# A change to a kernel

A Trainium2 kernel in Tile for eight cores. Each change is traced through the code before it is run; then its result is given, and at the end why.

## The inputs

From the reference program:

~~~python
kernel_name = 'mk_xattn_ffn_d1_seqx_r4_acd5a2'
~~~

The reference program's inputs, by name, type and shape, before any split over the cores:

~~~text
x: bfloat16 [16, 256, 256]
ctx_1024: bfloat16 [16, 256, 256]
L0_xattn_Wq: bfloat16 [256, 256]
L0_xattn_Wk: bfloat16 [256, 256]
L0_xattn_Wv: bfloat16 [256, 256]
L0_xattn_Wo: bfloat16 [256, 256]
L0_ffn_gate_w: bfloat16 [2, 256]
L0_ffn_w1: bfloat16 [2, 256, 1024]
L0_ffn_b1: bfloat16 [2, 1024]
L0_ffn_w2: bfloat16 [2, 1024, 256]
L0_ffn_b2: bfloat16 [2, 256]
L0_ffn_sw1: bfloat16 [256, 1024]
L0_ffn_sb1: bfloat16 [1024]
L0_ffn_sw2: bfloat16 [1024, 256]
L0_ffn_sb2: bfloat16 [256]
~~~

## The kernel

This version passes the check below.

~~~python
from contextlib import ExitStack
from concourse import mybir
from concourse.masks import make_identity
BF = mybir.dt.bfloat16
F32 = mybir.dt.float32
I32 = mybir.dt.int32
ALU = mybir.AluOpType
ACTF = mybir.ActivationFunctionType
AX = mybir.AxisListType
ET = mybir.EngineType
H = 16
SAFE = 80.0**2 / 16.0
def input_shard_spec():
    c = ("core_a", "core_b", "hbm")
    return {"x": (c, None, None), "ctx_1024": (c, None, None)}
def kernel(tc, ins, outs):
    nc = tc.nc
    x, ctx, out = ins["x"], ins["ctx_1024"], outs[0]
    Wq, Wk, Wv, Wo = (ins["L0_xattn_W" + c] for c in "qkvo")
    V = nc.vector
    S = nc.scalar
    P = nc.gpsimd
    T = nc.tensor
    with (
        tc.sbuf_pool(name="const", bufs=1) as cp,
        tc.sbuf_pool(name="work", bufs=2) as wp,
        tc.sbuf_pool(name="pt", bufs=6) as ptp,
        tc.psum_pool(name="ps", bufs=2) as ps,
        ExitStack() as phase,
    ):
        pools = {}
        xs = cp.tile([128, 2, 2, 256], BF, name="xs")
        cs = cp.tile([128, 2, 2, 256], BF, name="cs")
        wn = [cp.tile([128, 2, 256], BF, name=f"wn{i}") for i in range(4)]
        def ld(eng, dst, src):
            eng.dma_start(out=dst, in_=src)
        def wld(eng, i, w):
            ld(eng, wn[i][:], w.rearrange("(k p) d -> p k d", p=128))
        def xld(eng, dst, src, b):
            ld(eng, dst[:, b], src[b].rearrange("(p s) d -> p s d", s=2))
        wld(nc.sync, 1, Wq)
        wld(nc.scalar, 0, Wk)
        xld(nc.sync, xs, x, 0)
        xld(nc.sync, cs, ctx, 0)
        xld(nc.sync, xs, x, 1)
        wld(nc.sync, 2, Wv)
        xld(nc.sync, cs, ctx, 1)
        wld(nc.sync, 3, Wo)
        rows = cp.tile([28, 128], BF, name="rows")
        b2 = cp.tile([3, 256], BF, name="b2")
        ld(nc.sync, rows[0:16, :], ins["L0_ffn_b1"].rearrange("e (j p) -> (e j) p", p=128))
        ld(nc.sync, rows[16:24, :], ins["L0_ffn_sb1"].rearrange("(j p) -> j p", p=128))
        ld(nc.sync, rows[24:28, :], ins["L0_ffn_gate_w"].rearrange("e (k p) -> (e k) p", p=128))
        ld(nc.sync, b2[0:2, :], ins["L0_ffn_b2"][:, :])
        ld(nc.sync, b2[2:3, :], ins["L0_ffn_sb2"].rearrange("(o d) -> o d", o=1))
        w1 = [cp.tile([128, 2, 1024], BF, name=f"w1_{e}") for e in range(3)]
        w2 = [cp.tile([128, 8, 256], BF, name=f"w2_{e}") for e in range(3)]
        for e in (2, 1, 0):
            src = ins["L0_ffn_sw1"] if e == 2 else ins["L0_ffn_w1"][e]
            ld(nc.sync, w1[e][:], src.rearrange("(k p) h -> p k h", p=128))
        for e in (2, 1, 0):
            src = ins["L0_ffn_sw2"] if e == 2 else ins["L0_ffn_w2"][e]
            ld(nc.sync, w2[e][:], src.rearrange("(j p) d -> p j d", p=128))
        ident = cp.tile([128, 128], BF, name="ident")
        warm = cp.tile([128, 256], BF, name="warm")
        mhalf = cp.tile([128, 2], F32, name="mhalf")
        mult = cp.tile([128, 1], F32, name="mult")
        ones = cp.tile([3, 128], BF, name="ones")
        vbd = [cp.tile([128, 2, H, 68], BF, name=f"vbd{b}") for b in range(2)]
        meo = cp.tile([128, 2], F32, name="meo")
        hind = cp.tile([128, 8], BF, name="hind")
        blk = cp.tile([128, 128], BF, name="blk")
        dia3 = cp.tile([128, 128], BF, name="dia3")
        hindw = cp.tile([128, 2, 8], BF, name="hindw")
        ones128 = cp.tile([128, 1], BF, name="ones128")
        wT = [cp.tile([128, 2, 256], BF, name=f"wT{i}") for i in range(4)]
        x1 = [cp.tile([128, 2, 256], F32, name=f"x1_{b}") for b in range(2)]
        x1b = [cp.tile([128, 2, 256], F32, name=f"x1b_{b}") for b in range(2)]
        ys = [[cp.tile([128, 256], BF, name=f"ys{b}{s}") for s in range(2)] for b in range(2)]
        every = [[cp.tile([128, 8, 256], BF, name=f"every{b}{s}") for s in range(2)] for b in range(2)]
        qT = [[cp.tile([128, 2, 256], BF, name=f"qT{b}{e}") for e in range(2)] for b in range(2)]
        kT = [[cp.tile([128, 2, 256], BF, name=f"kT{b}{e}") for e in range(2)] for b in range(2)]
        cT = [cp.tile([128, 2, 256], BF, name=f"cT{b}") for b in range(2)]
        xT = [cp.tile([128, 2, 256], BF, name=f"xT{b}") for b in range(2)]
        hT = [cp.tile([128, 24, 256], BF, name=f"hT{b}") for b in range(2)]
        ac = [cp.tile([128, 2, 4, 256], BF, name=f"ac{b}") for b in range(2)]
        bias = cp.tile([128, 28], F32, name="bias")
        gd = cp.tile([128, 2], F32, name="gd")
        gw = cp.tile([128, 2, 128], BF, name="gw")
        b2bc = cp.tile([128, 256], F32, name="b2bc")
        def mm(dt=F32):
            return ps.tile([128, 512 if dt == F32 else 1024], dt, tag="mm", name="mm")
        def pvt(dt=F32):
            return pools["at"].tile([128, 512 if dt == F32 else 1024], dt, tag="pv", name="pv")
        def sct(dt=F32):
            return pools["at"].tile([128, 2, 512 if dt == F32 else 1024], dt, tag="sc", name="sc")
        def acopy(out, in_):
            S.activation(out=out, in_=in_, func=ACTF.Copy)
        def vcopy(out, in_):
            V.tensor_copy(out=out, in_=in_)
        def two(t):
            return t.rearrange("p (k f) -> p k f", k=2)
        def weight_T(i, copy, pt):
            pt = two(pt[:, 0:512])
            for ik in range(2):
                for ok in range(2):
                    T.transpose(pt[:, ik, ok * 128 : ok * 128 + 128], wn[i][:, ok, ik * 128 : ik * 128 + 128], ident[:])
            copy(out=wT[i][:], in_=pt)
        def token_T(src, o, copy, pt):
            pt = two(pt[:, 0:512])
            for k in range(2):
                for s in range(2):
                    T.transpose(pt[:, k, s * 128 : s * 128 + 128], src[:, s, k * 128 : k * 128 + 128], ident[:])
            copy(out=o[:], in_=pt)
        def ln_sums(src):
            st = wp.tile([128, 2, 6], F32, name="st")
            for s in range(2):
                V.bn_stats(out=st[:, s], in_=src[:, s])
            return st
        def ln_rstd(st):
            mv = wp.tile([128, 2, 2], F32, name="mv")
            rs = wp.tile([128, 2], F32, name="rs")
            for s in range(2):
                V.bn_aggr(out=mv[:, s], in_=st[:, s])
            V.tensor_scalar(out=rs[:], in0=mv[:, :, 1], scalar1=1e-5, scalar2=None, op0=ALU.add)
            P.tensor_tensor(out=rs[:], in0=rs[:], in1=mhalf[:], op=ALU.pow)
            return mv, rs
        def ln_stats(src):
            return ln_rstd(ln_sums(src))
        def ln_apply(src, mv, rs):
            xn = wp.tile([128, 2, 256], BF, name="xn")
            for s in range(2):
                V.tensor_scalar(
                    out=xn[:, s], in0=src[:, s], scalar1=mv[:, s, 0:1], scalar2=rs[:, s : s + 1],
                    op0=ALU.subtract, op1=ALU.mult,
                )
            return xn
        def proj_T(p, w, src, ot):
            for k in range(2):
                T.matmul(p, lhsT=wT[w][:, k, ot * 128 : ot * 128 + 128], rhs=src[:, k], start=k == 0, stop=k == 1)
        def k_even(b, p, ot):
            V.tensor_scalar(out=kT[b][0][:, ot], in0=p, scalar1=meo[:, 0:1], scalar2=None, op0=ALU.mult)
        def k_odd(b, p, ot):
            S.activation(out=kT[b][1][:, ot], in_=p, func=ACTF.Copy, scale=meo[:, 1:2])
        def key_bounds(b, squares, pn):
            for ot in range(2):
                for s in range(2):
                    for i, sq in enumerate(squares[ot]):
                        T.matmul(
                            pn[:, ot, s], lhsT=sq[:, s * 128 : s * 128 + 128], rhs=hindw[:, ot],
                            start=i == 0, stop=i == len(squares[ot]) - 1,
                        )
            bad = cp.tile([128, 32], BF, name=f"bad{b}")
            V.tensor_scalar(
                out=bad[:], in0=pn.rearrange("p o s h -> p (o s h)"), scalar1=SAFE, scalar2=None, op0=ALU.is_gt
            )
            return bad
        def all_safe(b, bad, pf):
            T.matmul(pf[0:1, 0:32], lhsT=ones128[:], rhs=bad[:], start=True, stop=True)
            good = cp.tile([1, 1], I32, name=f"good{b}")
            nm = cp.tile([1, 1], F32, name=f"nm{b}")
            V.tensor_reduce(out=nm[:], in_=pf[0:1, 0:32], axis=AX.X, op=ALU.max)
            V.tensor_scalar(out=good[:], in0=nm[:], scalar1=0.5, scalar2=None, op0=ALU.is_le)
            return good
        def load_flag(good):
            return nc.values_load(
                good[0:1, 0:1], engines=[ET.PE, ET.DVE], min_val=0, max_val=1,
                skip_runtime_bounds_check_because="is_le gives 0 or 1",
            )
        def values(b, p, copy):
            for s in range(2):
                for k in range(2):
                    T.matmul(p[:, s], lhsT=cT[b][:, k, s * 128 : s * 128 + 128], rhs=wT[2][:, k], start=k == 0, stop=k == 1)
            vs = wp.tile([128, 2, 256], BF, name="vs")
            copy(out=vs[:], in_=p)
            for c in range(4):
                pr_ = slice(32 * c, 32 * c + 32)
                P.tensor_copy(
                    out=vbd[b][pr_, :, :, 16 * c : 16 * c + 16], in_=vs[pr_].rearrange("p s (h d) -> p s h d", d=16)
                )
        def unit(n):
            g, e = n // 2, n % 2
            return g // 2, e, g % 2
        def qk(n, qs, ks):
            ot, e, w = unit(n)
            sc = sct()
            for kt in range(2):
                for i in range(2):
                    r = slice(32 * (2 * w + i), 32 * (2 * w + i) + 32)
                    T.matmul(
                        sc[:, i, kt * 256 : kt * 256 + 256],
                        lhsT=ks[e][r, ot, kt * 128 : kt * 128 + 128], rhs=qs[e][r, ot], start=True, stop=True,
                    )
            return sc
        def ex(sc, p, scale):
            S.activation(out=p[:].rearrange("p i k q -> p i (k q)"), in_=sc[:], func=ACTF.Exp, scale=scale)
        def ptile():
            return ptp.tile([128, 2, 2, 256], BF, name="p")
        def pv(b, m, pts, warmups=0):
            g, s = m // 2, m % 2
            o = pvt()
            for _ in range(warmups):
                T.matmul(o[:, 0:256], lhsT=warm[:, 0:128], rhs=warm[:], start=True, stop=True)
            o = o[:].rearrange("p (h f) -> p h f", h=4)
            for e in range(2):
                for i in range(2):
                    for kt in range(2):
                        T.matmul(
                            o[:, 2 * i + e, 0:68], lhsT=pts[e][:, i, kt, s * 128 : s * 128 + 128],
                            rhs=vbd[b][:, kt, 4 * g + 2 * i + e], start=kt == 0, stop=kt == 1,
                        )
            rr = wp.tile([128, 4, 4], F32, name="rr", bufs=4)
            V.reciprocal(out=rr[:], in_=o[:, :, 64:68])
            V.tensor_tensor(
                out=ac[b][:, s, :, 64 * g : 64 * g + 64].rearrange("p c (h d) -> p h c d", d=16),
                in0=o[:, :, 0:64].rearrange("p h (c d) -> p h c d", d=16),
                in1=rr[:].rearrange("p h (c o) -> p h c o", o=1).to_broadcast([128, 4, 4, 16]),
                op=ALU.mult,
            )
        def shift_by_max(b):
            ind = cp.tile([128, 256], BF, name=f"ind{b}")
            mng = cp.tile([128, 2, 128], BF, name=f"mng{b}")
            rowc = cp.tile([128, 4], F32, name=f"rowc{b}")
            idc = ident[:].rearrange("p (g u d) -> p g u d", g=4, u=2)
            iv = ind[:].rearrange("p (s c q) -> p c s q", s=2, c=4)
            for e in range(2):
                V.memset(ind[:], 0.0)
                for c in range(4):
                    V.tensor_reduce(out=rowc[:, c : c + 1], in_=idc[:, :, 1 - e, c], axis=AX.X, op=ALU.add)
                    V.tensor_scalar(out=iv[:, c], in0=iv[:, c], scalar1=rowc[:, c : c + 1], scalar2=None, op0=ALU.add)
                V.tensor_scalar(out=qT[b][e][:], in0=qT[b][e][:], scalar1=meo[:, e : e + 1], scalar2=None, op0=ALU.mult)
                for s in range(2):
                    for ot in range(2):
                        V.memset(mng[:, ot], 0.0)
                        for g in range(4):
                            r = slice(32 * g, 32 * g + 32)
                            pm = mm()
                            T.matmul(
                                pm[:, 0:256], lhsT=qT[b][e][r, ot, s * 128 : s * 128 + 128], rhs=kT[b][e][r, ot],
                                start=True, stop=True,
                            )
                            c0 = 32 * g + 16 * (1 - e)
                            V.tensor_reduce(
                                out=mng[:, ot, c0 : c0 + 4],
                                in_=pm[:, 0:256].rearrange("p (s c q) -> p c s q", s=2, c=4),
                                axis=AX.XY, op=ALU.max, negate=True,
                            )
                    for ot in range(2):
                        pmt = mm(BF)
                        T.transpose(pmt[:, 0:128], mng[:, ot], ident[:])
                        qs = qT[b][e][:, ot, s * 128 : s * 128 + 128]
                        V.tensor_tensor(out=qs, in0=qs, in1=pmt[:, 0:128], op=ALU.add)
                for ot in range(2):
                    V.tensor_tensor(out=kT[b][e][:, ot], in0=kT[b][e][:, ot], in1=ind[:], op=ALU.add)
        def out_proj(b, aT, po):
            for s in range(2):
                for k in range(2):
                    T.matmul(po[:, s], lhsT=aT[:, k, s * 128 : s * 128 + 128], rhs=wT[3][:, k], start=k == 0, stop=k == 1)
        def gate_split(xT):
            pg = mm()
            for k in range(2):
                T.matmul(pg[:, 0:256], lhsT=gw[:, k], rhs=xT[:, k], start=k == 0, stop=k == 1)
            xe = wp.tile([128, 2, 2, 256], BF, name="xe")
            for k in range(2):
                V.scalar_tensor_tensor(out=xe[:, 1, k], in0=pg[:, 0:256], scalar=0.0, in1=xT[:, k], op0=ALU.is_gt, op1=ALU.mult)
            P.tensor_tensor(out=xe[:, 0], in0=xT[:], in1=xe[:, 1], op=ALU.subtract)
            return [xe[:, 0], xe[:, 1], xT]
        JS = list(range(16, 24)) + list(range(8, 16)) + list(range(0, 8))
        def hidden(b, j, xx, ph, on_act):
            e = j // 8
            for k in range(2):
                T.matmul(ph, lhsT=w1[e][:, k, (j % 8) * 128 : (j % 8) * 128 + 128], rhs=xx[:, k], start=k == 0, stop=k == 1)
            if on_act:
                S.activation(out=hT[b][:, j], in_=ph, func=ACTF.Relu, bias=bias[:, j : j + 1])
            else:
                V.tensor_scalar(out=hT[b][:, j], in0=ph, scalar1=bias[:, j : j + 1], scalar2=0.0, op0=ALU.add, op1=ALU.max)
        def hidden_n(b, n, xx):
            j = JS[n]
            ph = pools["ff"].tile([128, 256], F32, tag="ph", name="ph", bufs=6)
            hidden(b, j, xx[j // 8], ph[:], n % 3 != 2 if b == 0 else n % 2 == 0)
        def ffn_out(b, s):
            py = pools["ff"].tile([128, 256], F32, tag="ph", name="py", bufs=6)
            for n, j in enumerate(JS):
                T.matmul(py[:], lhsT=hT[b][:, j, s * 128 : s * 128 + 128], rhs=w2[j // 8][:, j % 8], start=n == 0, stop=n == 23)
            V.tensor_tensor(out=ys[b][s][:], in0=py[:], in1=x1b[b][:, s], op=ALU.add)
        def after(b):
            st = {}
            def a0():
                st["aT"] = wp.tile([128, 2, 256], BF, name="aT")
                half(0)
            def half(ot):
                pa = mm()[:, 0:256]
                for s in range(2):
                    for c in range(4):
                        T.matmul(
                            pa[:, s * 128 : s * 128 + 128], lhsT=ac[b][:, s, c, ot * 128 : ot * 128 + 128],
                            rhs=(dia3 if c == 3 else ident)[:], start=c == 0, stop=c == 3,
                        )
                V.tensor_copy(out=st["aT"][:, ot], in_=pa)
            def a1():
                half(1)
            def a2():
                po = two(mm()[:])
                out_proj(b, st["aT"], po)
                V.tensor_tensor(out=x1[b][:], in0=po, in1=xs[:, b], op=ALU.add)
                st["ln"] = ln_stats(x1[b])
            def a3():
                st["xn"] = ln_apply(x1[b], *st["ln"])
                P.tensor_tensor(
                    out=x1b[b][:], in0=x1[b][:],
                    in1=b2bc[:].rearrange("p (o d) -> p o d", o=1).to_broadcast([128, 2, 256]), op=ALU.add,
                )
            def a4():
                st["x2T"] = wp.tile([128, 2, 256], BF, name="x2T")
                token_T(st["xn"], st["x2T"], vcopy, mm(BF)[:])
            def a5():
                st["xx"] = gate_split(st["x2T"])
            return st, [a0, a1, a2, a3, a4, a5]
        ev = [e[:] for es in every for e in es]
        with (
            tc.collective(replica_groups=[list(range(8))], shared_outs=ev, sems=4) as cc,
            tc.manual_schedule(engines={ET.PE, ET.Activation, ET.DVE, ET.Pool}),
        ):
            pools["at"] = phase.enter_context(tc.psum_pool(name="at", bufs=2))
            V.memset(warm[:], 0.0)
            make_identity(nc, ident[:])
            P.memset(mhalf[:], -0.5)
            wps = sct()
            def pad(n):
                for _ in range(n):
                    T.matmul(wps[:, 0, 0:256], lhsT=warm[:, 0:128], rhs=warm[:], start=True, stop=True)
            pad(11)
            for r in range(4):
                V.memset(mult[32 * r : 32 * r + 32, :], float(r + 1))
            V.memset(ones[:], 1.0)
            V.memset(ones128[:], 1.0)
            V.memset(vbd[0][:], 0.0)
            for b in range(2):
                if b == 1:
                    P.memset(vbd[1][:], 0.0)
                for c in range(4):
                    (V if b == 0 else P).memset(vbd[b][32 * c : 32 * c + 32, :, :, 64 + c : 65 + c], 1.0)
            idv = ident[:].rearrange("p (g e d) -> p e g d", g=4, e=2)
            for e in range(2):
                V.tensor_reduce(out=meo[:, e : e + 1], in_=idv[:, e], axis=AX.XY, op=ALU.add)
            with nc.allow_low_precision("sums of zeros and one 1"):
                V.tensor_reduce(out=hind[:], in_=ident[:].rearrange("p (h d) -> p h d", d=16), axis=AX.X, op=ALU.add)
            P.tensor_copy(
                out=blk[:].rearrange("p (h d) -> p h d", d=16),
                in_=hind[:].rearrange("p (h o) -> p h o", o=1).to_broadcast([128, 8, 16]),
            )
            ln0 = ln_stats(xs[:, 0])
            weight_T(1, acopy, mm(BF)[:])
            weight_T(0, acopy, mm(BF)[:])
            token_T(cs[:, 0], cT[0], vcopy, pvt(BF)[:])
            gr = two(pvt()[:, 0:256])
            for ot in range(2):
                for k in range(2):
                    w = wT[1][:, k, ot * 128 : ot * 128 + 128]
                    T.matmul(gr[:, ot], lhsT=w, rhs=w, start=k == 0, stop=k == 1)
            sums1 = ln_sums(xs[:, 1])
            gab = cp.tile([128, 2, 128], BF, name="gab")
            S.activation(out=gab[:], in_=gr, func=ACTF.Abs)
            P.tensor_tensor(
                out=gab[:], in0=gab[:], in1=blk[:].rearrange("p (o f) -> p o f", o=1).to_broadcast([128, 2, 128]), op=ALU.mult
            )
            pad(1)
            pk = [mm(), mm()]
            k2 = [wp.tile([128, 256], BF, name="k2") for _ in range(2)]
            for ot in range(2):
                proj_T(pk[ot][:, 0:256], 0, cT[0], ot)
                S.activation(out=k2[ot][:], in_=pk[ot][:, 0:256], func=ACTF.Square)
            xn = ln_apply(xs[:, 0], *ln0)
            weight_T(2, acopy, sct(BF)[:, 0])
            k_odd(0, pk[0][:, 0:256], 0)
            ph = pvt()[:, 0:16].rearrange("p (o h) -> p o h", o=2)
            for ot in range(2):
                T.matmul(ph[:, ot], lhsT=gab[:, ot], rhs=hind[:], start=True, stop=True)
            x0p = pvt(BF)[:]
            token_T(xn, xT[0], lambda out, in_: None, x0p)
            pad(2)
            ln1 = ln_rstd(sums1)
            V.tensor_copy(out=hindw[:], in_=ph)
            V.tensor_copy(out=xT[0][:], in_=two(x0p[:, 0:512]))
            bad0 = key_bounds(0, [[k2[0][:]], [k2[1][:]]], pvt()[:, 0:32].rearrange("p (o s h) -> p o s h", o=2, s=2))
            values(0, two(sct()[:, 0]), acopy)
            k_odd(0, pk[1][:, 0:256], 1)
            S.activation(out=kT[0][0][:, 1], in_=pk[1][:, 0:256], func=ACTF.Copy, scale=meo[:, 0:1])
            k_even(0, pk[0][:, 0:256], 0)
            good0 = all_safe(0, bad0, pvt())
            for ot in range(2):
                pq = pvt()[:, 0:256]
                proj_T(pq, 1, xT[0], ot)
                vcopy(qT[0][0][:, ot], pq)
                P.tensor_copy(out=qT[0][1][:, ot], in_=qT[0][0][:, ot])
            with tc.If(load_flag(good0) == 0):
                shift_by_max(0)
            pend = {}
            st = {}
            def start_unit(b, n):
                pend[b, n] = ptile()
                ex(qk(n, qT[b], kT[b]), pend[b, n], 0.25)
            def finish_unit(b, m, warm=0):
                pv(b, m, [pend[b, m // 2 * 2 + e] for e in range(2)], warm)
            def f_c1():
                token_T(cs[:, 1], cT[1], vcopy, mm(BF)[:])
                st["xn1"] = ln_apply(xs[:, 1], *ln1)
            def f_k1():
                st["pk"] = two(mm()[:])
                for ot in range(2):
                    proj_T(st["pk"][:, ot], 0, cT[1], ot)
                S.activation(out=kT[1][1][:], in_=st["pk"], func=ACTF.Copy, scale=meo[:, 1:2])
            def f_x1():
                V.tensor_scalar(out=kT[1][0][:], in0=st["pk"], scalar1=meo[:, 0:1], scalar2=None, op0=ALU.mult)
                st["sq"] = [wp.tile([128, 2, 256], BF, name="k21") for _ in range(2)]
                for e in range(2):
                    P.tensor_tensor(out=st["sq"][e][:], in0=kT[1][e][:], in1=kT[1][e][:], op=ALU.mult)
                token_T(st["xn1"], xT[1], vcopy, mm(BF)[:])
            def f_v1():
                values(1, two(mm()[:]), acopy)
            def f_q1():
                pq = two(mm()[:])
                for ot in range(2):
                    proj_T(pq[:, ot], 1, xT[1], ot)
                V.tensor_copy(out=qT[1][0][:], in_=pq)
                P.tensor_copy(out=qT[1][1][:], in_=qT[1][0][:])
            def f_norm():
                pn = mm()[:, 0:32].rearrange("p (o s h) -> p o s h", o=2, s=2)
                st["bad"] = key_bounds(1, [[q[:, ot] for q in st["sq"]] for ot in range(2)], pn)
                weight_T(3, vcopy, mm(BF)[:])
                P.tensor_scalar(out=dia3[:], in0=ident[:], scalar1=mult[:], scalar2=None, op0=ALU.mult)
            def f_flag():
                st["good1"] = all_safe(1, st["bad"], mm())
                f_const()
            def f_if():
                with tc.If(load_flag(st["good1"]) == 0):
                    shift_by_max(1)
            def f_const():
                pr = mm(BF)
                T.transpose(pr[:, 0:28], rows[:], ident[0:28, 0:28])
                V.tensor_copy(out=bias[:], in_=pr[:, 0:28])
                V.tensor_tensor(out=gd[:], in0=bias[:, 26:28], in1=bias[:, 24:26], op=ALU.subtract)
                P.tensor_copy(out=gw[:], in_=gd[:].rearrange("p (k o) -> p k o", o=1).to_broadcast([128, 2, 128]))
                pb = mm()
                T.matmul(pb[:, 0:256], lhsT=ones[:], rhs=b2[:], start=True, stop=True)
                V.tensor_copy(out=b2bc[:], in_=pb[:, 0:256])
            fills0 = [f_c1, f_k1, f_x1, f_v1, f_q1, f_norm, f_flag, f_if]
            done = {0: [], 1: [], 2: [], 7: [4, 5]}
            for n in range(8):
                start_unit(0, n)
                for m in done.get(n, [n - 3]):
                    finish_unit(0, m, warm=(0, 0, 0, 0, 0, 2, 2, 0)[n])
                fills0[n]()
            s0, steps0 = after(0)
            s1, steps1 = after(1)
            at = {0: steps0[0], 2: steps0[1], 3: steps0[2], 5: steps0[3], 6: steps0[4]}
            done = {0: [], 1: [(0, 6), (0, 7)], 2: [], 7: [(1, 4), (1, 5)]}
            for n in range(8):
                start_unit(1, n)
                for u in done.get(n, [(1, n - 3)]):
                    finish_unit(*u, warm=(0, 0, 0, 0, 2, 2, 1, 0)[n])
                if n in at:
                    at[n]()
            steps1[0]()
            finish_unit(1, 6)
            finish_unit(1, 7)
            phase.close()
            pools["ff"] = phase.enter_context(tc.psum_pool(name="ff", bufs=2, reuse_waits="tile"))
            s0["xx"] = [None, None, s0["x2T"]]
            n = 0
            for f, k in zip([lambda: None, steps0[5]] + steps1[1:], (1, 2, 1, 7, 3, 3, 7)):
                f()
                for _ in range(k):
                    hidden_n(0, n, s0["xx"])
                    n += 1
            def send(b, s):
                cc.remote_dma_broadcast_einops(every[b][s][:], ys[b][s][:], remote_sem=cc.sems[2 * b + s], repeat="R p f -> S p R f")
            for s in range(2):
                ffn_out(0, s)
                send(0, s)
            for n in range(24):
                hidden_n(1, n, s1["xx"])
            for s in range(2):
                ffn_out(1, s)
                send(1, s)
            for b in range(2):
                for s in range(2):
                    cc.wait_inc(cc.sems[2 * b + s], 16, acquire=[every[b][s][:]])
        ov = out.rearrange("(r b) (p s) d -> b s p r d", b=2, s=2)
        for b in range(2):
            for s in range(2):
                nc.sync.dma_start(out=ov[b, s], in_=every[b][s][:])
~~~

## The check

Each version is built for the chip and then run in the instruction-level simulator with its race detector on. The run must end, and the outputs must be finite and agree with the reference within bounds. A version can fail by a data race, a semaphore race, a deadlock, NaN or inf, wrong values, a read of memory that it has not written, or a refusal by the build. The simulator fills memory that was never written with NaN and refuses most reads of bytes that still belong to an earlier tile. Tile gives a tile its slot at its first write; tiles of one tag take their slots in the order in which the code first writes them, while other ready work may be reordered; a deadlock over slots is found when the kernel is built. The race detector takes semaphore waits and drains, with what follows from them, as order. Queue order serves between TensorE's matmuls and transposes, except in the row-tile case below; on another engine it does not order a compute instruction's write after an earlier compute instruction's read, whatever the distance. It also counts as data races, when nothing orders them, two engines on one PSUM bank and 32-partition quadrant, reads included; two matmuls from different row tiles of one tiling mode into one bank and quadrant; and two Pool instructions in which different Q7 cores both read or both write the same 16 partitions, the cores being counted from each operand's start partition. A wait on an engine's compute instruction covers its earlier compute instructions. Most reads of SBUF or PSUM bytes last written under another tensor's name are refused, padding included.

## Change 1, to the kernel above

~~~diff
--- before.py
+++ after.py
@@ -36,15 +36,17 @@
             eng.dma_start(out=dst, in_=src)
         def wld(eng, i, w):
             ld(eng, wn[i][:], w.rearrange("(k p) d -> p k d", p=128))
-        def xld(eng, dst, src, b):
-            ld(eng, dst[:, b], src[b].rearrange("(p s) d -> p s d", s=2))
+        def xld(b):
+            ld(nc.sync, xs[:, b], x[b].rearrange("(p s) d -> p s d", s=2))
+        def cld(b):
+            ld(nc.sync, cs[:, b], ctx[b].rearrange("(k p) d -> p k d", k=2))
         wld(nc.sync, 1, Wq)
         wld(nc.scalar, 0, Wk)
-        xld(nc.sync, xs, x, 0)
-        xld(nc.sync, cs, ctx, 0)
-        xld(nc.sync, xs, x, 1)
+        xld(0)
+        cld(0)
+        xld(1)
         wld(nc.sync, 2, Wv)
-        xld(nc.sync, cs, ctx, 1)
+        cld(1)
         wld(nc.sync, 3, Wo)
         rows = cp.tile([28, 128], BF, name="rows")
         b2 = cp.tile([3, 256], BF, name="b2")
@@ -66,10 +68,9 @@
         mhalf = cp.tile([128, 2], F32, name="mhalf")
         mult = cp.tile([128, 1], F32, name="mult")
         ones = cp.tile([3, 128], BF, name="ones")
-        vbd = [cp.tile([128, 2, H, 68], BF, name=f"vbd{b}") for b in range(2)]
+        vbd = [cp.tile([128, 2, H, 34], BF, name=f"vbd{b}") for b in range(2)]
         meo = cp.tile([128, 2], F32, name="meo")
         hind = cp.tile([128, 8], BF, name="hind")
-        blk = cp.tile([128, 128], BF, name="blk")
         dia3 = cp.tile([128, 128], BF, name="dia3")
         hindw = cp.tile([128, 2, 8], BF, name="hindw")
         ones128 = cp.tile([128, 1], BF, name="ones128")
@@ -138,10 +139,12 @@
         def proj_T(p, w, src, ot):
             for k in range(2):
                 T.matmul(p, lhsT=wT[w][:, k, ot * 128 : ot * 128 + 128], rhs=src[:, k], start=k == 0, stop=k == 1)
+        def k_odd(b, p, ot):
+            S.activation(out=kT[b][1][:, ot], in_=p, func=ACTF.Copy, scale=meo[:, 1:2])
         def k_even(b, p, ot):
             V.tensor_scalar(out=kT[b][0][:, ot], in0=p, scalar1=meo[:, 0:1], scalar2=None, op0=ALU.mult)
-        def k_odd(b, p, ot):
-            S.activation(out=kT[b][1][:, ot], in_=p, func=ACTF.Copy, scale=meo[:, 1:2])
+        def k_even_act(b, p, ot):
+            S.activation(out=kT[b][0][:, ot], in_=p, func=ACTF.Copy, scale=meo[:, 0:1])
         def key_bounds(b, squares, pn):
             for ot in range(2):
                 for s in range(2):
@@ -173,14 +176,13 @@
                     T.matmul(p[:, s], lhsT=cT[b][:, k, s * 128 : s * 128 + 128], rhs=wT[2][:, k], start=k == 0, stop=k == 1)
             vs = wp.tile([128, 2, 256], BF, name="vs")
             copy(out=vs[:], in_=p)
-            for c in range(4):
-                pr_ = slice(32 * c, 32 * c + 32)
+            for c in range(2):
+                pr_ = slice(64 * c, 64 * c + 64)
                 P.tensor_copy(
-                    out=vbd[b][pr_, :, :, 16 * c : 16 * c + 16], in_=vs[pr_].rearrange("p s (h d) -> p s h d", d=16)
+                    out=vbd[b][pr_, :, :, 17 * c : 17 * c + 16], in_=vs[pr_].rearrange("p s (h d) -> p s h d", d=16)
                 )
         def unit(n):
-            g, e = n // 2, n % 2
-            return g // 2, e, g % 2
+            return n // 4, n // 2 % 2, n % 2
         def qk(n, qs, ks):
             ot, e, w = unit(n)
             sc = sct()
@@ -196,25 +198,27 @@
             S.activation(out=p[:].rearrange("p i k q -> p i (k q)"), in_=sc[:], func=ACTF.Exp, scale=scale)
         def ptile():
             return ptp.tile([128, 2, 2, 256], BF, name="p")
-        def pv(b, m, pts, warmups=0):
-            g, s = m // 2, m % 2
+        def pv(b, n, pt, warmups=0):
+            ot, e, w = unit(n)
             o = pvt()
             for _ in range(warmups):
                 T.matmul(o[:, 0:256], lhsT=warm[:, 0:128], rhs=warm[:], start=True, stop=True)
-            o = o[:].rearrange("p (h f) -> p h f", h=4)
-            for e in range(2):
+            for s in range(2):
                 for i in range(2):
                     for kt in range(2):
+                        f = 34 * (4 * s + 2 * i + kt)
                         T.matmul(
-                            o[:, 2 * i + e, 0:68], lhsT=pts[e][:, i, kt, s * 128 : s * 128 + 128],
-                            rhs=vbd[b][:, kt, 4 * g + 2 * i + e], start=kt == 0, stop=kt == 1,
+                            o[:, f : f + 34], lhsT=pt[:, i, kt, s * 128 : s * 128 + 128],
+                            rhs=vbd[b][:, kt, 8 * ot + 4 * w + 2 * i + e], start=True, stop=True,
                         )
-            rr = wp.tile([128, 4, 4], F32, name="rr", bufs=4)
-            V.reciprocal(out=rr[:], in_=o[:, :, 64:68])
+            ov = o[:, 0:272].rearrange("p (s i c f) -> p s i c f", s=2, i=2, c=4)
+            rr = wp.tile([128, 2, 2, 4], F32, name="rr", bufs=4)
+            V.reciprocal(out=rr[:].rearrange("p s i c -> p (s i c)"), in_=o[:, 0:272].rearrange("p (n f) -> p n f", f=17)[:, :, 16])
+            h0 = 128 * ot + 64 * w
             V.tensor_tensor(
-                out=ac[b][:, s, :, 64 * g : 64 * g + 64].rearrange("p c (h d) -> p h c d", d=16),
-                in0=o[:, :, 0:64].rearrange("p h (c d) -> p h c d", d=16),
-                in1=rr[:].rearrange("p h (c o) -> p h c o", o=1).to_broadcast([128, 4, 4, 16]),
+                out=ac[b][:, :, :, h0 : h0 + 64].rearrange("p s c (i e d) -> p s e i c d", i=2, e=2)[:, :, e],
+                in0=ov[:, :, :, :, 0:16],
+                in1=rr[:].rearrange("p s i (c o) -> p s i c o", o=1).to_broadcast([128, 2, 2, 4, 16]),
                 op=ALU.mult,
             )
         def shift_by_max(b):
@@ -222,7 +226,7 @@
             mng = cp.tile([128, 2, 128], BF, name=f"mng{b}")
             rowc = cp.tile([128, 4], F32, name=f"rowc{b}")
             idc = ident[:].rearrange("p (g u d) -> p g u d", g=4, u=2)
-            iv = ind[:].rearrange("p (s c q) -> p c s q", s=2, c=4)
+            iv = ind[:].rearrange("p (c q) -> p c q", c=4)
             for e in range(2):
                 V.memset(ind[:], 0.0)
                 for c in range(4):
@@ -242,8 +246,8 @@
                             c0 = 32 * g + 16 * (1 - e)
                             V.tensor_reduce(
                                 out=mng[:, ot, c0 : c0 + 4],
-                                in_=pm[:, 0:256].rearrange("p (s c q) -> p c s q", s=2, c=4),
-                                axis=AX.XY, op=ALU.max, negate=True,
+                                in_=pm[:, 0:256].rearrange("p (c q) -> p c q", c=4),
+                                axis=AX.X, op=ALU.max, negate=True,
                             )
                     for ot in range(2):
                         pmt = mm(BF)
@@ -338,17 +342,13 @@
             for b in range(2):
                 if b == 1:
                     P.memset(vbd[1][:], 0.0)
-                for c in range(4):
-                    (V if b == 0 else P).memset(vbd[b][32 * c : 32 * c + 32, :, :, 64 + c : 65 + c], 1.0)
+                for c in range(2):
+                    (V if b == 0 else P).memset(vbd[b][64 * c : 64 * c + 64, :, :, 17 * c + 16 : 17 * c + 17], 1.0)
             idv = ident[:].rearrange("p (g e d) -> p e g d", g=4, e=2)
             for e in range(2):
                 V.tensor_reduce(out=meo[:, e : e + 1], in_=idv[:, e], axis=AX.XY, op=ALU.add)
             with nc.allow_low_precision("sums of zeros and one 1"):
                 V.tensor_reduce(out=hind[:], in_=ident[:].rearrange("p (h d) -> p h d", d=16), axis=AX.X, op=ALU.add)
-            P.tensor_copy(
-                out=blk[:].rearrange("p (h d) -> p h d", d=16),
-                in_=hind[:].rearrange("p (h o) -> p h o", o=1).to_broadcast([128, 8, 16]),
-            )
             ln0 = ln_stats(xs[:, 0])
             weight_T(1, acopy, mm(BF)[:])
             weight_T(0, acopy, mm(BF)[:])
@@ -361,80 +361,74 @@
             sums1 = ln_sums(xs[:, 1])
             gab = cp.tile([128, 2, 128], BF, name="gab")
             S.activation(out=gab[:], in_=gr, func=ACTF.Abs)
-            P.tensor_tensor(
-                out=gab[:], in0=gab[:], in1=blk[:].rearrange("p (o f) -> p o f", o=1).to_broadcast([128, 2, 128]), op=ALU.mult
-            )
             pad(1)
             pk = [mm(), mm()]
             k2 = [wp.tile([128, 256], BF, name="k2") for _ in range(2)]
             for ot in range(2):
                 proj_T(pk[ot][:, 0:256], 0, cT[0], ot)
                 S.activation(out=k2[ot][:], in_=pk[ot][:, 0:256], func=ACTF.Square)
-            xn = ln_apply(xs[:, 0], *ln0)
-            weight_T(2, acopy, sct(BF)[:, 0])
-            k_odd(0, pk[0][:, 0:256], 0)
             ph = pvt()[:, 0:16].rearrange("p (o h) -> p o h", o=2)
             for ot in range(2):
                 T.matmul(ph[:, ot], lhsT=gab[:, ot], rhs=hind[:], start=True, stop=True)
+            xn = ln_apply(xs[:, 0], *ln0)
+            k_odd(0, pk[0][:, 0:256], 0)
+            k_even_act(0, pk[0][:, 0:256], 0)
+            hb = hind[:].rearrange("p (o h) -> p o h", o=1).to_broadcast([128, 2, 8])
+            V.tensor_tensor(out=hindw[:], in0=ph, in1=hb, op=ALU.mult)
+            k_even(0, pk[1][:, 0:256], 1)
+            weight_T(2, acopy, sct(BF)[:, 0])
+            k_odd(0, pk[1][:, 0:256], 1)
+            pad(2)
             x0p = pvt(BF)[:]
             token_T(xn, xT[0], lambda out, in_: None, x0p)
+            bad0 = key_bounds(0, [[k2[0][:]], [k2[1][:]]], pvt()[:, 0:32].rearrange("p (o s h) -> p o s h", o=2, s=2))
+            V.tensor_copy(out=xT[0][:], in_=two(x0p[:, 0:512]))
             pad(2)
+            good0 = all_safe(0, bad0, pvt())
             ln1 = ln_rstd(sums1)
-            V.tensor_copy(out=hindw[:], in_=ph)
-            V.tensor_copy(out=xT[0][:], in_=two(x0p[:, 0:512]))
-            bad0 = key_bounds(0, [[k2[0][:]], [k2[1][:]]], pvt()[:, 0:32].rearrange("p (o s h) -> p o s h", o=2, s=2))
-            values(0, two(sct()[:, 0]), acopy)
-            k_odd(0, pk[1][:, 0:256], 1)
-            S.activation(out=kT[0][0][:, 1], in_=pk[1][:, 0:256], func=ACTF.Copy, scale=meo[:, 0:1])
-            k_even(0, pk[0][:, 0:256], 0)
-            good0 = all_safe(0, bad0, pvt())
+            pad(1)
+            pq = pvt()[:, 0:256]
+            proj_T(pq, 1, xT[0], 0)
+            acopy(qT[0][0][:, 0], pq)
+            pq = pvt()[:, 0:256]
+            proj_T(pq, 1, xT[0], 1)
+            acopy(qT[0][0][:, 1], pq)
             for ot in range(2):
-                pq = pvt()[:, 0:256]
-                proj_T(pq, 1, xT[0], ot)
-                vcopy(qT[0][0][:, ot], pq)
                 P.tensor_copy(out=qT[0][1][:, ot], in_=qT[0][0][:, ot])
-            with tc.If(load_flag(good0) == 0):
+            values(0, two(mm()[:]), acopy)
+            flag0 = load_flag(good0)
+            with tc.If(flag0 == 0):
                 shift_by_max(0)
             pend = {}
             st = {}
             def start_unit(b, n):
                 pend[b, n] = ptile()
                 ex(qk(n, qT[b], kT[b]), pend[b, n], 0.25)
-            def finish_unit(b, m, warm=0):
-                pv(b, m, [pend[b, m // 2 * 2 + e] for e in range(2)], warm)
+            def finish_unit(b, n, warm=0):
+                pv(b, n, pend[b, n], warm)
             def f_c1():
                 token_T(cs[:, 1], cT[1], vcopy, mm(BF)[:])
                 st["xn1"] = ln_apply(xs[:, 1], *ln1)
             def f_k1():
-                st["pk"] = two(mm()[:])
+                pk = two(mm()[:])
                 for ot in range(2):
-                    proj_T(st["pk"][:, ot], 0, cT[1], ot)
-                S.activation(out=kT[1][1][:], in_=st["pk"], func=ACTF.Copy, scale=meo[:, 1:2])
+                    proj_T(pk[:, ot], 0, cT[1], ot)
+                k1 = wp.tile([128, 2, 256], BF, name="k1")
+                vcopy(k1[:], pk)
+                st["sq"] = wp.tile([128, 2, 256], BF, name="k21")
+                P.tensor_tensor(out=st["sq"][:], in0=k1[:], in1=k1[:], op=ALU.mult)
+                for e in range(2):
+                    V.tensor_scalar(out=kT[1][e][:], in0=k1[:], scalar1=meo[:, e : e + 1], scalar2=None, op0=ALU.mult)
             def f_x1():
-                V.tensor_scalar(out=kT[1][0][:], in0=st["pk"], scalar1=meo[:, 0:1], scalar2=None, op0=ALU.mult)
-                st["sq"] = [wp.tile([128, 2, 256], BF, name="k21") for _ in range(2)]
-                for e in range(2):
-                    P.tensor_tensor(out=st["sq"][e][:], in0=kT[1][e][:], in1=kT[1][e][:], op=ALU.mult)
                 token_T(st["xn1"], xT[1], vcopy, mm(BF)[:])
-            def f_v1():
-                values(1, two(mm()[:]), acopy)
             def f_q1():
                 pq = two(mm()[:])
                 for ot in range(2):
                     proj_T(pq[:, ot], 1, xT[1], ot)
                 V.tensor_copy(out=qT[1][0][:], in_=pq)
                 P.tensor_copy(out=qT[1][1][:], in_=qT[1][0][:])
-            def f_norm():
-                pn = mm()[:, 0:32].rearrange("p (o s h) -> p o s h", o=2, s=2)
-                st["bad"] = key_bounds(1, [[q[:, ot] for q in st["sq"]] for ot in range(2)], pn)
-                weight_T(3, vcopy, mm(BF)[:])
-                P.tensor_scalar(out=dia3[:], in0=ident[:], scalar1=mult[:], scalar2=None, op0=ALU.mult)
-            def f_flag():
-                st["good1"] = all_safe(1, st["bad"], mm())
-                f_const()
-            def f_if():
-                with tc.If(load_flag(st["good1"]) == 0):
-                    shift_by_max(1)
+            def f_v1():
+                values(1, two(mm()[:]), acopy)
             def f_const():
                 pr = mm(BF)
                 T.transpose(pr[:, 0:28], rows[:], ident[0:28, 0:28])
@@ -444,24 +438,34 @@
                 pb = mm()
                 T.matmul(pb[:, 0:256], lhsT=ones[:], rhs=b2[:], start=True, stop=True)
                 V.tensor_copy(out=b2bc[:], in_=pb[:, 0:256])
-            fills0 = [f_c1, f_k1, f_x1, f_v1, f_q1, f_norm, f_flag, f_if]
-            done = {0: [], 1: [], 2: [], 7: [4, 5]}
+                P.tensor_scalar(out=dia3[:], in0=ident[:], scalar1=mult[:], scalar2=None, op0=ALU.mult)
+            def f_norm():
+                pn = mm()[:, 0:32].rearrange("p (o s h) -> p o s h", o=2, s=2)
+                st["bad1"] = key_bounds(1, [[st["sq"][:, ot]] for ot in range(2)], pn)
+            def f_wo():
+                weight_T(3, vcopy, mm(BF)[:])
+            def f_flag():
+                st["good1"] = all_safe(1, st["bad1"], mm())
+            def f_if():
+                with tc.If(load_flag(st["good1"]) == 0):
+                    shift_by_max(1)
+            s0, steps0 = after(0)
+            s1, steps1 = after(1)
+            fills0 = [[f_c1], [f_const, f_k1], [f_x1], [f_q1, f_norm], [f_v1, f_flag], [f_wo], [], [steps0[0]]]
             for n in range(8):
                 start_unit(0, n)
-                for m in done.get(n, [n - 3]):
-                    finish_unit(0, m, warm=(0, 0, 0, 0, 0, 2, 2, 0)[n])
-                fills0[n]()
-            s0, steps0 = after(0)
-            s1, steps1 = after(1)
-            at = {0: steps0[0], 2: steps0[1], 3: steps0[2], 5: steps0[3], 6: steps0[4]}
-            done = {0: [], 1: [(0, 6), (0, 7)], 2: [], 7: [(1, 4), (1, 5)]}
+                if n == 5:
+                    f_if()
+                if n >= 2:
+                    finish_unit(0, n - 2, warm=(0, 0, 1, 0, 0, 1, 2, 1)[n])
+                for f in fills0[n]:
+                    f()
+            at = {2: steps0[1], 3: steps0[2], 5: steps0[3], 6: steps0[4], 7: steps1[0]}
             for n in range(8):
                 start_unit(1, n)
-                for u in done.get(n, [(1, n - 3)]):
-                    finish_unit(*u, warm=(0, 0, 0, 0, 2, 2, 1, 0)[n])
+                finish_unit(*((1, n - 2) if n >= 2 else (0, 6 + n)), warm=(2, 1, 0, 0, 1, 1, 1, 0)[n])
                 if n in at:
                     at[n]()
-            steps1[0]()
             finish_unit(1, 6)
             finish_unit(1, 7)
             phase.close()
~~~

### Trace

1. Diff, in order.
- `cld`: `cs` goes from token 2p+s to token 128k+p; `xs` keeps 2p+s.
- `vbd`: 34 columns per head instead of 68; `blk` is dropped.
- `k_even_act`: new, ScalarE writes `kT[b][0]`.
- `values`: two 64-partition Pool copies at columns 17c.
- `unit`: reordered to (ot, e, w). `pv`: one unit at a time, 8 groups of 34 columns in one `pv` bank, `rr` [128,2,2,4].
- `shift_by_max`: chunk views become `(c q)`.
- Setup: ones at columns 16 and 33; the block mask moves from `gab` to `hindw`.
- Prologue: reordered, `values(0)` moves to an `mm` tile.
- Fills: `k1`, one `k21`, `f_const` early, `f_if` at n=5, `steps0[0]` and `steps1[0]` inside the loops.

2. Do chunks stay the same keys? Before, partition p held tokens 2p and 2p+1, so the chunk was p//32 = token//64. Now kt holds tokens 128kt+p, so chunk = 2kt + p//64, again token//64. `token_T` puts token 128s+p in column s*128+p, so key columns are in token order. `iv` and the max over `pm` as `(c q)` with c=4 take 64 contiguous keys, which is the same chunk, and axis X leaves [128,4] for `mng[:, ot, c0 : c0 + 4]`. Consistent.

3. `vbd` contents. Partitions 0-63 get values in columns 0-15 and 1.0 in 16; partitions 64-127 get 17-32 and 33. All else is zero from the full memsets, which remain (`V.memset(vbd[0][:], 0.0)`, `P.memset(vbd[1][:], 0.0)`). The last column, 33, lies inside 34, and 34-byte offsets are aligned for bf16. Nothing in `rhs` is unwritten.

4. Pool cores on `vbd[1]`: the full memset has cores 4-7 on partitions 64-127, while the ones memset and the copy starting at 64 use cores 0-3. That is an overlapping write by different cores. Does something order it? The bytes overlap in one tile, so the dependency tracker sees a write after write, and it emits the needed semaphores. The two half copies touch disjoint partitions, and the copy and the ones memset have disjoint columns with the same cores. The `vs` halves are read once each. The overlap on `vbd[1]` is closed by tracked dependencies.

5. `pv` indices. f = 34*(4s+2i+kt): first 0, a middle one (s=1,i=0,kt=0) 136, last 34*7 = 238, ending at 272 of 512. The view with f=17 gives index n = 8s+4i+2kt+c', thus (s,i,chunk); column 16 is the denominator. Each matmul has `start=True, stop=True`; no partial sum survives between groups, so clearing bits over the bank costs nothing. Warmups write columns 0-255 first on the same TensorE queue and are overwritten. K is 128 for all of these, so no row-tile mixing.

6. Heads. n=0: ot 0, e 0, w 0; n=3: 0,1,1; n=7: 1,1,1. The head is `8 * ot + 4 * w + 2 * i + e`; n=7, i=1 gives 15. The slice h0 = 128ot+64w, viewed `(i e d)`, places (i,e) at 32i+16e, matching 16*(4w+2i+e). Every head is written once.

7. Is the `ac` write a legal operand? Its output steps are s 1024, i 32, c 256, d 1: four free dimensions that do not merge, while `in0` and `in1` merge to two. The former version needed three. The Trainium skill names the tensor-tensor layout as three 3-D patterns and keeps the partition count outside the pattern, which would leave only three pairs for the output. It does not say how the builder lowers a fourth. Nothing printed splits the instruction or proves a refusal, so this remains an open risk of H. Otherwise one input is in PSUM and one in SBUF, which VectorE allows.

8. The mask move. Before, |G|*blk then times `hind`. Now ph[m,h] sums |G| over head h, and `V.tensor_tensor(out=hindw[:], in0=ph, in1=hb` keeps only h = head(m). The same number results, since the mask is 0/1. `hind` is written by VectorE far earlier; `blk` has no remaining reader.

9. PSUM slots in the prologue. Both `mm` slots go to `pk`. Their last readers (`k_odd(0, pk[1]...)` and `k_even_act`) precede `values(0, two(mm()[:]), acopy)`. On `pv`: cT tile, `gr`, `ph`, `x0p`, then the `bad0` tile. That one needs `ph` released by the `hindw` product, issued earlier on VectorE and needing only earlier matmuls. The `all_safe` tile takes the slot the `bad` compare frees, and the two `pq` tiles follow released ones. `wps` holds one `sc` slot until the last `pad(1)`; `weight_T(2)` uses the other and is drained by an earlier `acopy`, before unit 0 asks. No cycle.

10. Two engines on `pk[1]`: ScalarE Square, VectorE `k_even`, ScalarE `k_odd`. Bank tracking within one tensor serialises them in program order. VectorE's `k_even` follows `hindw`, which waits on `ph` and so on the ScalarE Abs, already ahead. All four `kT[0][e][:, ot]` parts are written: pk0 by `k_odd` and `k_even_act`, pk1 by `k_even` and `k_odd`.

11. Row tiles in `qk`: i picks the bank, r the row tile; both kt matmuls of one bank use the same r. The next unit in a slot waits for its Exp, so different w never overlap in one bank. Safe.

12. Loops. Batch 0: start n, finish n-2; three of six `p` tiles live. `f_norm` (n=3) reads `st["sq"]` from `f_k1` (n=1); `f_flag` n=4; `f_if` n=5, after `f_q1` and before any batch 1 unit. `steps0[0]` at n=7 reads columns 0-127 of `ac[0]`, from units 0-3, finished by n=5. Batch 1: units (0,6),(0,7) finish at n=0,1, before `steps0[1]` at n=2 reads columns 128-255. `steps1[0]` at n=7 reads units 0-3 of batch 1, finished by n=5. `dia3` is written in `f_const` at n=1, after `mult` and `ident`.

13. Squares of batch 1: `k1` is the unmasked key in bf16, and its square equals the sum of the even and odd masked squares. The `k1` and `k21` tiles are small, and SBUF falls with `vbd` and `blk`. The tail's zip still has 7 steps and 24 hidden units.

14. Weighing: layout, mask, slots and read-after-write order all close. The one open place is the four-dimensional `ac` output of step 7, which would be a build refusal and would be met first. The riskiest new data access is the f=17 view of `o`, closed by `f = 34 * (4 * s + 2 * i + kt)`. The forecast is a pass, with the refusal as the main alternative.

Verdict before the run: it passes the check (chance of passing: 68 in 100).

### Result

The version passed the check.

## Why change 1 passed

A near version deadlocked:

~~~text
concourse.bass_interp.DeadlockException: Deadlock detected!
Tile mm_368 (needed by I-353, BassTileConditionalBlock from kernel.py::403) is waiting for a slot of tag 'mm' (without tag= or offset=, a tile's tag is its name) of pool 'ps' (bufs=2); only 1 of that tag's slots is held (by mm_342), but this control-flow block can't start until as many are free as its body uses.
If the tiles on a line above must be live at the same time, raise bufs= for their tag or give some of them another tag.
Core 0, ins I-509, InstTensorCopy from kernel.py::405 deadlocked waiting for instruction I-353, BassTileConditionalBlock from kernel.py::403 to start in instruction I-509
[cut]
~~~

From that version to this one (the hunks that bear on the fault; 5 others are left out):

~~~diff
--- before.py
+++ after.py
@@ -397,12 +397,7 @@
                 P.tensor_copy(out=qT[0][1][:, ot], in_=qT[0][0][:, ot])
             values(0, two(mm()[:]), acopy)
-            c1p = mm(BF)[:]
-            token_T(cs[:, 1], cT[1], lambda out, in_: None, c1p)
             flag0 = load_flag(good0)
-            pad(2)
             with tc.If(flag0 == 0):
                 shift_by_max(0)
-            V.tensor_copy(out=cT[1][:], in_=two(c1p[:, 0:512]))
-            xn1 = ln_apply(xs[:, 1], *ln1)
             pend = {}
             st = {}
@@ -412,4 +407,7 @@
             def finish_unit(b, n, warm=0):
                 pv(b, n, pend[b, n], warm)
+            def f_c1():
+                token_T(cs[:, 1], cT[1], vcopy, mm(BF)[:])
+                st["xn1"] = ln_apply(xs[:, 1], *ln1)
             def f_k1():
                 pk = two(mm()[:])
~~~

The place most easily broken is the slot count of tag `mm` at the two conditional blocks. `shift_by_max` allocates `pm = mm()` and `pmt = mm(BF)` from a pool with `bufs=2`. By the rule in the message, a control-flow block "can't start until as many are free as its body uses".

In the near version `c1p = mm(BF)[:]` was filled before `with tc.If(flag0 == 0):`, but its reader, `V.tensor_copy(out=cT[1][:], in_=two(c1p[:, 0:512]))`, stood after the block. The block (I-353, line 403) wanted the slot held by mm_342. The InstTensorCopy I-509, which waited for the block to start, stands at line 405, and counted from the hunk's first line that is this copy. The other `mm` tiles shown have their readers before the block, so mm_342 is `c1p`. The cycle was found when the kernel was built.

Here `token_T(cs[:, 1], cT[1], vcopy, mm(BF)[:])` sits in `f_c1`, after the first block, with its copy inside. Before that block, both `pk` tiles and the `values(0, two(mm()[:]), acopy)` tile have all their readers. Before `f_if()` at n == 5, every fill of n 0 to 4 has read its `mm` tiles, `all_safe(1, ...)` through `V.tensor_reduce`. The If bodies' slots can therefore come free.

On a chip. No chip run of this version is shown, and a pass in the simulator leaves that open.

The trace in hindsight. The forecast rested on closing layout, masks, prologue slots and order in steps 2 to 13, step 7 apart. Step 9 counted `mm`, `pv` and `sc` slots in the prologue and rightly found that the `pk` readers precede `values`, but it did not count the slots that `with tc.If(flag0 == 0):` needs. Step 12 checked only data order around `f_if`. The need for both `mm` slots to be free at each block, the risk that the near version's run shows, was never asked.

Step 7 left the four-dimensional `ac` output open, since "Nothing printed splits the instruction or proves a refusal". The result settles that the build accepts it, not how it is lowered.

To carry over. When tile allocations or copies move around a `tc.If`, list the tiles of each tag used in its body. Check that no tile written before the block keeps a slot the body needs while its last reader comes after the block.
